# A change to a kernel

A Trainium2 kernel in raw Bass. Each change is traced through the code before it is run; then its result is given, and at the end why.

## The inputs

The reference program's inputs, by name, type and shape:

~~~text
L0_attn_x: float32 [32, 256, 128]
L0_attn_norm_gamma: float32 [128]
L0_attn_norm_beta: float32 [128]
L0_attn_in_w: float32 [128, 768]
L0_attn_in_b: float32 [768]
L0_attn_conv_w: float32 [256, 1, 3]
L0_attn_conv_b: float32 [256]
L0_attn_A_log: float32 [256, 64]
L0_attn_B_p: float32 [256, 64]
L0_attn_C_p: float32 [256, 64]
L0_attn_D_p: float32 [256]
L0_attn_out_w: float32 [256, 128]
L0_attn_out_b: float32 [128]
L0_ffn_gate_w: float32 [16, 128]
L0_ffn_Wg: float32 [16, 256, 128]
L0_ffn_Wu: float32 [16, 256, 128]
L0_ffn_Wd: float32 [16, 128, 256]
L0_ffn_Ws_g: float32 [256, 128]
L0_ffn_Ws_u: float32 [256, 128]
L0_ffn_Ws_d: float32 [128, 256]
L1_attn_qkv_w: float32 [128, 384]
L1_attn_qkv_b: float32 [384]
L1_attn_gate_w: float32 [128, 128]
L1_attn_gate_b: float32 [128]
L1_attn_ln_g: float32 [128]
L1_attn_ln_b: float32 [128]
L1_ffn_gate_w: float32 [128, 8]
L1_ffn_gate_b: float32 [8]
L1_ffn_w1: float32 [8, 128, 512]
L1_ffn_b1: float32 [8, 512]
L1_ffn_w2: float32 [8, 512, 128]
L1_ffn_b2: float32 [8, 128]
L1_ffn_ws1: float32 [128, 512]
L1_ffn_bs1: float32 [512]
L1_ffn_ws2: float32 [512, 128]
L1_ffn_bs2: float32 [128]
L2_attn_W_dq: float32 [128, 32]
L2_attn_W_uq: float32 [32, 128]
L2_attn_W_dkv: float32 [128, 32]
L2_attn_W_uk: float32 [32, 128]
L2_attn_W_uv: float32 [32, 128]
L2_attn_W_o: float32 [128, 128]
L2_ffn_base_W: float32 [128, 128]
L2_ffn_base_b: float32 [128]
L2_ffn_shared_A: float32 [16, 128]
L2_ffn_shared_B: float32 [128, 16]
L2_ffn_routed_A: float32 [6, 16, 128]
L2_ffn_routed_B: float32 [6, 128, 16]
L2_ffn_router_W: float32 [6, 128]
L2_ffn_router_b: float32 [6]
L3_attn_W_in: float32 [128, 128]
L3_attn_b_in: float32 [128]
L3_attn_W_out: float32 [128, 128]
L3_attn_b_out: float32 [128]
L3_attn_decay: float32 []
L3_attn_mix: float32 []
L3_ffn_in_proj_w: float32 [384, 128]
L3_ffn_in_proj_b: float32 [384]
L3_ffn_out_proj_w: float32 [128, 128]
L3_ffn_out_proj_b: float32 [128]
L3_ffn_ln1_g: float32 [128]
L3_ffn_ln1_b: float32 [128]
L3_ffn_ln2_g: float32 [128]
L3_ffn_ln2_b: float32 [128]
L3_ffn_w_group: float32 [128, 4]
L3_ffn_b_group: float32 [4]
L3_ffn_w_expert: float32 [4, 128, 2]
L3_ffn_b_expert: float32 [4, 2]
L3_ffn_w1: float32 [8, 128, 256]
L3_ffn_b1: float32 [8, 256]
L3_ffn_w2: float32 [8, 256, 128]
L3_ffn_b2: float32 [8, 128]
~~~

## The kernel

This version passes the check below. Parts that the changes do not touch are left out, as marked.

~~~python
from contextlib import ExitStack, contextmanager
import concourse.bass as bass
from concourse import mybir
from concourse.alu_op_type import AluOpType as ALU
ACT = mybir.ActivationFunctionType
AX = mybir.AxisListType.X
F32 = mybir.dt.float32
BF16 = mybir.dt.bfloat16
I32 = mybir.dt.int32
ds = bass.ds
P = 128
NB, SEQ, D = 32, 256, 128
TPB = SEQ // P
NT = NB * TPB
UT = 4
U = UT * P
# ... lines 17 to 19 left out
CB = INNER // P
# ... lines 21 to 24 left out
NH, HD = 16, 8
# ... lines 26 to 46 left out
OFF, NPACK = {}, 0
# ... lines 48 to 113 left out
def build(nc, x_in, pack_in, maskb_in, w0_in, w1_in, w3_in, out, ktab, ychan, q_stack, k_stack, ones_rows, v_ones,
          m_parts, xs1, xs3, ys):
    ctx = ExitStack()
    with ctx:
# ... lines 118 to 122 left out
        def sb(name, shape, dt=F32, stack=ctx):
            return stack.enter_context(nc.sbuf_tensor(name, shape, dt))
        def bank(name, stack, n=1):
# ... lines 126 to 234 left out
        attns = {t: dict(
            {k: sig(f"{t}_{k}", n) for k, n in (
                ("s1", units), ("mx", units), ("mf", 1), ("ms", 3), ("ml", 1), ("mt", 1), ("mc", 1), ("mout", 16), ("min", 16),
                ("vp", 2), ("s2", NH), ("ex", NH), ("pv", 4), ("ev", 2), ("tu", 2), ("rec", 2), ("on", 2), ("ot", 1),
# ... lines 239 to 250 left out
        def count(dve, src, first, n, *written):
            dve.wait_ge(*written)
            for t in range(n):
                dve.bn_stats(bn6[:, ds(first + t, 1), :], src[:, ds(first + t, 1), :])
# ... lines 255 to 290 left out
        def norm_tiles(dve, done, dst, src, first, n, r, ready_to_write, extra=None):
# ... lines 292 to 294 left out
            for t in range(n):
                ins = dve.tensor_scalar(dst[:, t, :], src[:, ds(first + t, 1), :].rearrange("p o d -> p (o d)"),
                                        mean[:, ds(first + t, 1)], r[:, ds(first + t, 1)], ALU.subtract, ALU.mult)
# ... lines 298 to 304 left out
        SI, SJ = 8, SEQ // 8
        QUAD = P // 4
        rows_of = ((2, xs1), (1, xs3))
        with ExitStack() as st:
# ... lines 309 to 311 left out
            far = sb("k_far", [P, P, SI], stack=st)
# ... lines 313 to 318 left out
            k_ones = sb("k_ones", [3 * NH, SEQ], BF16, stack=st)
# ... lines 320 to 324 left out
            with nc.Block() as block:
                c0 = n_chain[0]
                @block.vector
                def _(dve):
# ... lines 329 to 338 left out
                    rates = rate[:, :].unsqueeze(2)
                    dve.tensor_tensor(far[:, :, :], rates.to_broadcast([P, P, SI]),
                                      c("tvec").rearrange("p (i j) -> p i j", j=SJ)[:, :, 0].unsqueeze(1).to_broadcast([P, P, SI]),
                                      ALU.mult).then_inc(k_spaced, 1)
                    dve.tensor_tensor(near[:, :, :], rates.to_broadcast([P, P, SJ]),
                                      c("tvec", 0, SJ).unsqueeze(1).to_broadcast([P, P, SJ]), ALU.mult).then_inc(k_spaced, 1)
                    dve.wait_ge(k_decayed, 1)
                    dve.wait_ge(k_gained, 1)
                    dve.tensor_tensor(far[:, :, :], far[:, :, :], gain[:, :].unsqueeze(2).to_broadcast([P, P, SI]), ALU.mult
# ... lines 348 to 358 left out
                def _(pe):
# ... lines 360 to 366 left out
                    half = at_col[:, :, :, :].rearrange("p b (h q) j -> p (b h) (q j)", h=2)
                    for n in range(2 * CB):
                        pe.matmul(ps_k[:, n, :], at_row[:, :, :].rearrange("p g i -> p (g i)"), half[:, n, :],
# ... lines 370 to 372 left out
                    for q in range(QUAD):
                        for g in range(4):
                            for b in range(CB):
                                rows = slice(NSTATE * b, NSTATE * (b + 1))
                                n, col = 2 * b + q // (QUAD // 2), q % (QUAD // 2) * SJ
                                ins = pe.matmul(ps_k[QUAD * g:QUAD * g + SI, n, col:col + SJ], far[rows, 4 * q + g, :],
                                                near[rows, 4 * q + g, :], start=False, stop=True, skip_group_check=True)
                    ins.then_inc(k_summed, 1)
                @block.scalar
                def _(act):
# ... lines 383 to 385 left out
                    act.activation(far[:, :, :], far[:, :, :], ACT.Exp, scale=-1.0).then_inc(k_decayed, 1)
# ... lines 387 to 405 left out
                def _(sp):
# ... lines 407 to 413 left out
                    for g in range(4):
                        to = bass.AP(ktab.tensor, ktab.offset + g * (P + SEQ) + P, [[SJ, SI], [4 * (P + SEQ), CB * QUAD], [1, SJ]])
                        sp.dma_start(to, ksb[QUAD * g:QUAD * g + SI, :, :].rearrange("p n (q j) -> p (n q) j", j=SJ)
# ... lines 417 to 421 left out
        with ExitStack() as st_u:
# ... lines 423 to 507 left out
            with ExitStack() as st:
# ... lines 509 to 511 left out
                SLOTS = 4
# ... lines 513 to 581 left out
        with ExitStack() as st:
# ... lines 583 to 594 left out
            with pool.loop_block(NU) as block:
# ... lines 596 to 632 left out
                def _(gp):
                    def biased(n, j, r):
                        gp.wait_ge(*c_grown.now(n, 1))
                        xs = x_res[:, ds(n * UT, UT), :]
                        gp.tensor_tensor(xs, xs, every_row("outb").unsqueeze(1).to_broadcast([P, UT, D]), ALU.add
# ... lines 638 to 684 left out
        def route(tag, src, weights, bias, n_out, logits, h_all=None, affine=None, fetch=None):
            fr, lg, kept, aff, put = routes[tag]
            S = 3
            with ExitStack() as st:
# ... lines 689 to 692 left out
                with pool.loop_block(NU) as block:
# ... lines 694 to 702 left out
                    def _(dve):
                        def normed(n, j, r):
# ... lines 705 to 711 left out
                            dve.tensor_tensor(nrm[j][:, :, :], nrm[j][:, :, :],
                                              affine[0].unsqueeze(1).to_broadcast([P, UT, D]), ALU.mult).then_inc(aff.sem, 1)
                            dve.wait_ge(*aff.now(n, 2))
                            dve.tensor_tensor(nrm[j][:, :, :], nrm[j][:, :, :],
                                              affine[1].unsqueeze(1).to_broadcast([P, UT, D]), ALU.add
                                              ).then_inc(fr.nrm.sem, 1)
                        def keep(n, j, r):
                            dve.wait_ge(*lg.now(n, 1))
                            to, got = logits[:, ds(n * UT, UT), :], ps_l[:, j, 0:UT * n_out].rearrange("p (t e) -> p t e", t=UT)
                            if bias is None:
                                ins = dve.tensor_copy(to, got)
                            else:
                                ins = dve.tensor_tensor(to, got, bias.unsqueeze(1).to_broadcast([P, UT, n_out]), ALU.add)
# ... lines 725 to 749 left out
        def softmax_rows(dve, lg, out_e, m, s, n):
            link(dve, dve.tensor_reduce(m, lg, AX, ALU.max))
            link(dve, dve.tensor_tensor(out_e, lg, m.unsqueeze(2).to_broadcast([P, NT, n]), ALU.subtract))
# ... lines 753 to 758 left out
        with ExitStack() as st_d:
# ... lines 760 to 762 left out
            with ExitStack() as st:
                mx = sb("d_max", [P, NT], stack=st)
# ... lines 765 to 773 left out
                with nc.Block() as block:
                    k0, p0 = n_chain[0], n_pe[0]
                    @block.vector
                    def _(dve):
                        link(dve, dve.memset(zero[:, :], 0.0))
                        softmax_rows(dve, score[:, :, :], score[:, :, :], mx[:, :], rs[:, :], E0)
                        link(dve, dve.tensor_tensor(score[:, :, :], score[:, :, :],
                                                    rs[:, :].unsqueeze(2).to_broadcast([P, NT, E0]), ALU.mult))
# ... lines 782 to 800 left out
                        for g in range(NG):
                            half = ps_p[:, g // 2, (g % 2) * SEQ:(g % 2 + 1) * SEQ]
                            link(dve, dve.tensor_copy(pv[:, g], half.rearrange("p (h b e) -> p h b e", h=TPB, b=8)))
# ... lines 804 to 823 left out
            SLOTS = E0 * CAP
            with ExitStack() as st_x:
                xg = sb("xg", [P, E0, NB, CAP], stack=st_x)
                with ExitStack() as st:
# ... lines 828 to 831 left out
                    with pool.loop_block(NB // S) as block:
                        @block.vector
                        def _(dve):
                            with dve.Fori(0, NB // S) as i:
                                for j in range(S):
                                    norm_tiles(dve, g_n, nrm[j], x_res, (i * S + j) * TPB, TPB, rstd,
                                               g_mm.last(i, j + 1))
                                    for h in range(TPB):
                                        pl = place[:, ds((i * S + j) * TPB + h, 1), :].rearrange("p o e -> p (o e)")
                                        ins = dve.tensor_tensor(hot[j][:, h], pl.unsqueeze(2).to_broadcast([P, E0, CAP]),
                                                                c("iota").unsqueeze(1).to_broadcast([P, E0, CAP]),
# ... lines 843 to 880 left out
                        def at(i, n):
                            return xe[:, ds(i * (2 * NB * CAP) + n * 512, 512)]
# ... lines 883 to 940 left out
                with ExitStack() as st:
# ... lines 942 to 953 left out
                    with pool.loop_block(NB) as block:
                        @block.vector
                        def _(dve):
                            def normed(n, j, r):
                                norm_tiles(dve, fr_f.nrm, nrm, x_res, n * TPB, TPB, rstd, fr_f.tps.last(n, 1))
                            def weighted(n, j, r):
                                dve.wait_ge(*f_pt.last(n, 2))
                                for h in range(TPB):
                                    pl = place[:, ds(n * TPB + h, 1), :].rearrange("p o e -> p (o e)")
                                    dve.tensor_tensor(hot[:, h], pl.unsqueeze(2).to_broadcast([P, E0, CAP]),
                                                      c("iota").unsqueeze(1).to_broadcast([P, E0, CAP]),
                                                      ALU.is_equal).then_inc(f_h0.sem, 1)
                                for h in range(TPB):
                                    dve.wait_ge(*f_h0.now(n, h + 1))
                                    sc = score[:, ds(n * TPB + h, 1), :].rearrange("p o e -> p (o e)")
                                    dve.tensor_tensor(hot[:, h], hot[:, h], sc.unsqueeze(2).to_broadcast([P, E0, CAP]),
# ... lines 970 to 1192 left out
        def sorted_experts(tag, sel, weight, src, xs, w, w_in, f_dim, func, normed=None):
# ... lines 1194 to 1201 left out
            with ExitStack() as st:
# ... lines 1203 to 1207 left out
                with ExitStack() as sta:
# ... lines 1209 to 1220 left out
                    with nc.Block() as block:
# ... lines 1222 to 1227 left out
                        def _(dve):
# ... lines 1229 to 1240 left out
                            link(dve, dve.tensor_tensor(step_of[:, :, :],
                                                        cum[:, :, NT - 1].unsqueeze(2).to_broadcast([P, n_exp, NT]),
                                                        edge[:, :].unsqueeze(1).to_broadcast([P, n_exp, NT]), ALU.is_gt))
# ... lines 1244 to 1251 left out
                            link(dve, dve.tensor_tensor(loc[:, :, :], loc[:, :, :],
                                                        base[:, :].unsqueeze(1).to_broadcast([P, NT, n_exp]), ALU.add))
# ... lines 1254 to 1261 left out
                            link(dve, dve.tensor_tensor(past[:, :, :],
                                                        c("tvec", 0, n_tiles).unsqueeze(2).to_broadcast([P, n_tiles, n_exp - 1]),
                                                        tend[:, 0:n_exp - 1].unsqueeze(1).to_broadcast([P, n_tiles, n_exp - 1]),
# ... lines 1265 to 1404 left out
                with ExitStack() as ste:
# ... lines 1406 to 1431 left out
                    with pool.loop_block(n_tiles) as block:
# ... lines 1433 to 1446 left out
                        def _(dve):
# ... lines 1448 to 1454 left out
                            def step(n, j, r, ahead, now, behind):
# ... lines 1456 to 1459 left out
                                if ahead and j % 4 == 3:
                                    m, rm = next_of(j, r, 1)
                                    g = m // 4
                                    to = xt[:, 4 * g:4 * g + 4, D + 1]
                                    for half in (2 * g, 2 * g + 1):
                                        dve.wait_ge(*e_load[half].now(rm, 16))
                                    dve.wait_ge(*e_key.now(rm, g - 1))
                                    dve.scalar_tensor_tensor(empty[g][:, :], to, float(spare),
# ... lines 1468 to 1472 left out
                                    dve.tensor_tensor(key[g][:, :], empty[g][:, :], to, ALU.add).then_inc(e_key.sem, 1)
# ... lines 1474 to 1537 left out
        def collect(tag, choices, acc):
            loads, adds = collects[tag]
            S = len(loads)
            with ExitStack() as st:
                CT = 2 * UT
                steps = NT // CT // S
                got = [sb(f"{tag}_got{j}", [P, choices, CT, D], stack=st) for j in range(S)]
                of_choice = [ys[k * NB * SEQ:(k + 1) * NB * SEQ, :].rearrange("(p t) d -> p t d", p=P) for k in range(choices)]
                with pool.loop_block(steps) as block:
                    @block.sync
                    def _(sp):
                        with sp.Fori(0, steps) as i:
                            for j in range(S):
                                sp.wait_ge(*adds[j].last(i, choices))
                                for k in range(choices):
                                    sp.dma_start(got[j][:, k], of_choice[k][:, ds((i * S + j) * CT, CT), :]
                                                 ).then_inc(loads[j].sem, 16)
                    @block.vector
                    def _(dve):
                        with dve.Fori(0, steps) as i:
                            for k in range(choices):
                                for j in range(S):
# ... lines 1560 to 1563 left out
                                    dve.tensor_tensor(xs_u, xs_u, got[j][:, k], ALU.add).then_inc(adds[j].sem, 1)
                            for j in range(S):
                                count(dve, acc, (i * S + j) * CT, CT, *adds[j].now(i, choices))
        def pick(dve, sel, lg, m, w3, n):
            link(dve, dve.tensor_reduce(m, lg, AX, ALU.max))
            link(dve, dve.tensor_tensor(sel, lg, m.unsqueeze(2).to_broadcast([P, NT, n]), ALU.is_equal))
            rank = c("rank", 0, n).unsqueeze(1).to_broadcast([P, NT, n])
            link(dve, dve.tensor_tensor(sel, sel, rank, ALU.mult))
            link(dve, dve.tensor_reduce(w3, sel, AX, ALU.max))
            link(dve, dve.tensor_tensor(sel, sel, w3.unsqueeze(2).to_broadcast([P, NT, n]), ALU.is_equal))
        def over_tiles(v, n):
            return v.unsqueeze(2).to_broadcast([P, NT, n])
        stats(x_res)
        with ExitStack() as st1:
            h_all = sb("h_all1", [P, NT * P], stack=st1)
            s1, s2 = (sb(f"m1_sel{j}", [P, NT, E1], stack=st1) for j in range(2))
# ... lines 1580 to 1583 left out
            with ExitStack() as st:
                t1 = sb("m1_t", [P, NT], stack=st)
                with nc.Block() as block:
                    k0 = n_chain[0]
                    @block.vector
                    def _(dve):
                        pick(dve, s1[:, :, :], lg[:, :, :], m1[:, :], t1[:, :], E1)
                        link(dve, dve.scalar_tensor_tensor(lg[:, :, :], s1[:, :, :], -BIG, lg[:, :, :], ALU.mult, ALU.add))
# ... lines 1592 to 1602 left out
            sorted_experts("e1", (s1[:, :, :], s2[:, :, :]), (m1[:, :], m2[:, :]), x_res, xs1, w, w1_in, F1, ACT.Gelu,
# ... lines 1604 to 1607 left out
        SLOTS = 4
        VW = HD + 1
        def project(tag, src, w, buffers, load, keep=None, clear=False):
            fr, s = projections[tag]
            with ExitStack() as st:
# ... lines 1613 to 1618 left out
                v1 = [sb(f"{tag}_v{j}", [P, UT, NH, HD + 1], stack=st) for j in range(S)]
# ... lines 1620 to 1622 left out
                with pool.loop_block(NU) as block:
                    k_set = n_chain[0] + S
                    @block.vector
                    def _(dve):
# ... lines 1627 to 1642 left out
                        def split_on(n, j, r):
# ... lines 1644 to 1649 left out
                            to, got = v1[j][:, :, :, 0:HD], ps_v[:, 0, :].rearrange("p (t h e) -> p t h e", t=UT, h=NH)
                            if w["bv"] is None:
                                ins = dve.tensor_copy(to, got)
                            else:
                                bv = w["bv"].rearrange("p (h e) -> p h e", h=NH).unsqueeze(1).to_broadcast([P, UT, NH, HD])
                                ins = dve.tensor_tensor(to, got, bv, ALU.add)
                            ins.then_inc(s["vc"].sem, 1)
                        staggered(dve, NU, S, (0, normed), (2, split_on), (1, split))
                        if clear:
                            dve.wait_ge(loaded, 32)
                            link(dve, dve.tensor_copy(buffers["mskb"][:, :], buffers["msk"][:, :]))
                    if clear:
                        @block.gpsimd
                        def _(gp):
                            for u in range(SLOTS):
                                gp.memset(buffers["sk"][u][:, :, :], 0.0).then_inc(cleared, 1)
                                gp.memset(buffers["sq"][u][:, :, :], 0.0).then_inc(cleared, 1)
                    if keep is not None:
                        @block.gpsimd
                        def _(gp):
                            def kept(n, j, r):
                                gp.wait_ge(*fr.nrm.now(n, 1))
                                gp.tensor_tensor(keep[0][:, ds(n * UT, UT), :], nrm[j][:, :, :],
                                                 keep[1].unsqueeze(1).to_broadcast([P, UT, D]), ALU.add
# ... lines 1674 to 1712 left out
                    def _(sp):
                        sp.wait_ge(chained, k_set)
                        def store(n, j, r):
                            sp.wait_ge(*s["lo"].now(n, 2))
                            row = 0
                            for i in range(3):
                                to = [d.rearrange("h e a t -> (h e) a t")[:, row:row + 3 - i, ds(n * U, U)]
                                      for d in (q_stack, k_stack)]
                                sp.dma_start(to[0], parts[j][:, 0, 0:3 - i, :]).then_inc(s["stored"][j].sem, 16)
                                sp.dma_start(to[1], parts[j][:, 1, i:i + 1, :].to_broadcast([P, 3 - i, U])
# ... lines 1723 to 1726 left out
                                         v1[j][:, :, :, :].rearrange("p t h e -> p t (h e)")
                                         ).then_inc(s["v_stored"][j].sem, 16)
                        if clear:
                            sp.dma_start(buffers["msk"][:, :], maskb_in).then_inc(loaded, 16)
                        staggered(sp, NU, S, (0, store))
                        if clear:
                            sp.wait_ge(cleared, 2 * SLOTS)
                            for u in range(SLOTS):
                                sp.dma_start(buffers["sk"][u][KR:KM, :, :], ones_rows).then_inc(ones_in, 16)
                        for j in range(SLOTS * SEQ // U):
                            sp.wait_ge(*s["stored"][j].now(0, PARTS))
                            sp.wait_ge(*s["v_stored"][j].now(0, 16))
                        for u in range(SLOTS):
                            load(sp, u, u, first_in[tag.replace("p", "h")][u])
                        for j in range(S):
                            last = len(range(j, NU, S)) - 1
                            sp.wait_ge(*s["stored"][j].now(last, PARTS))
                            sp.wait_ge(*s["v_stored"][j].now(last, 16))
        HG = 4
        GROUPS = NH // HG
        BLOCKS = GROUPS // 2
        def attend(tag, causal, dst, w, buffers, load):
            s = attns[tag]
            scale = HD ** -0.5
            SW = SEQ + P if causal else TPB * SEQ
            UNITS = s["mx"].per
            def at(name, b, k):
                return s[name].now(b, k)
            def head(h):
                g, j = h // HG, h % HG
                return 8 * (g // 2) + 2 * j + g % 2
            with ExitStack() as st:
                sq, sk, mskb = (buffers[n] for n in ("sq", "sk", "mskb"))
                vb = [sb(f"{tag}_vb{u}", [P, TPB, NH, VW], stack=st) for u in range(SLOTS)]
                vp = [sb(f"{tag}_vp{n}", [P, TPB, NH, 32], stack=st) for n in range(2)]
                nm = [sb(f"{tag}_nm{n}", [P, NH, TPB], stack=st) for n in range(2)]
                mpart = sb(f"{tag}_mpart", [P, TPB, 3, NH], BF16, stack=st)
                mrest = sb(f"{tag}_mrest", [P, TPB, NH], stack=st)
                mT = sb(f"{tag}_mT", [3 * NH, SEQ], BF16, stack=st)
                pt = [sb(f"{tag}_pt{n}", [P, HG, SW], stack=st) for n in range(2)]
                sums = [sb(f"{tag}_sums{n}", [P, SEQ], stack=st) for n in range(BLOCKS)]
                rec = sb(f"{tag}_rec", [P, TPB, 8], stack=st)
                on = sb(f"{tag}_on", [P, TPB, NH, HD], stack=st)
# ... lines 1770 to 1777 stand in the diff
                ps_mf = bank(f"{tag}_ps_m", st)
                ps_o, ps_m = ps_of[:, 0, 0:SEQ], ps_mf[:, 0, 0:SEQ]
                def run(eng, step):
                    for b in range(-2, 1):
                        step(b, b % SLOTS, b // SLOTS, first=True, turn=b >= -1, body=b >= 0, tail=False)
                    with eng.Fori(0, (NB - 4) // SLOTS) as i:
                        for v in range(1, SLOTS + 1):
                            step(i * SLOTS + v, v % SLOTS, i + v // SLOTS, first=True, turn=True, body=True, tail=True)
                    for b in range(NB - 3, NB + 1):
                        step(b, b % SLOTS, b // SLOTS, first=b + 2 < NB, turn=b + 1 < NB, body=b < NB, tail=True)
                def ahead(u, r, n):
                    return (u + n) % SLOTS, r + (u + n) // SLOTS
                with pool.loop_block(NB) as block:
                    k_set = n_chain[0] + 4
                    @block.sync
                    def _(sp):
                        def load_values(b, u, up):
                            sp.dma_start(vb[u][:, :, :, :].rearrange("p t h e -> p t (h e)"),
                                         v_ones[ds(b * TPB, TPB)].rearrange("t p w -> p t w")).then_inc(up, 16)
                        def step(b, u, r, first, turn, body, tail):
                            if first and tail and not (isinstance(b, int) and b + 3 >= NB):
                                sp.wait_ge(*at("pv", b, 0))
                                slot = ahead(u, r, 3)[0]
                                load(sp, b + 3, slot, s["loaded"][slot].sem)
                                load_values(b + 3, slot, s["loaded"][slot].sem)
                            if turn:
                                sp.wait_ge(*at("mc", b + 1, 1))
                                sp.wait_ge(*at("min", b + 1, 0))
                                sp.dma_start(m_parts.rearrange("a h t -> (a h) t"), mT[:, :]).then_inc(s["mout"].sem, 16)
                                sp.wait_ge(*at("mout", b + 1, 16))
                                sp.dma_start(sq[ahead(u, r, 1)[0]][KR:KM, :, :], m_parts).then_inc(s["min"].sem, 16)
                        for b in range(SLOTS):
                            load_values(b, b, first_v[tag])
                        run(sp, step)
                    @block.vector
                    def _(dve):
                        for n in range(2):
                            link(dve, dve.memset(vp[n][:, :, :, :], 0.0))
                        link(dve, dve.memset(zero[:, :], 0.0))
                        link(dve, dve.tensor_copy(identb[:, :], ident))
                        def maximum(b, u, k):
                            n = u % 2
                            dve.wait_ge(*at("s1", b, k + 1))
                            if k == 0:
                                dve.wait_ge(*at("ml", b, -1))
                            pair = ps_1[:, 2 * (k % 2):2 * (k % 2) + 2, :]
                            if not causal:
# ... lines 1825 to 1835 stand in the diff
                            dve.wait_ge(*at("tu", b, k + 1))
                            dve.wait_ge(*at("on", b, k))
                            dve.reciprocal(rec[:, :, :], tv[:, :, :, HD]).then_inc(s["rec"].sem, 1)
                            dve.wait_ge(*at("rec", b, k + 1))
                            if k == 0:
                                dve.wait_ge(*at("ot", b, 0))
                            dve.tensor_tensor(on[:, :, 8 * k:8 * (k + 1), :], tv[:, :, :, 0:HD],
                                              rec[:, :, :].unsqueeze(3).to_broadcast([P, TPB, 8, HD]), ALU.mult
                                              ).then_inc(s["on"].sem, 1)
                        def added(b):
                            dve.wait_ge(*at("out", b, 1))
                            xd = dst[:, ds(b * TPB, TPB), :]
                            dve.tensor_tensor(xd, xd, ps_m.rearrange("p (t d) -> p t d", t=TPB), ALU.add
# ... lines 1849 to 1855 stand in the diff
                                if k == UNITS - 1 and tail:
# ... lines 1857 to 1866 stand in the diff
                    @block.gpsimd
                    def _(gp):
                        gp.wait_ge(chained, k_set)
# ... lines 1870 to 1876 stand in the diff
                            gp.tensor_tensor(mrest[:, :, :], neg, mpart[:, :, 0, :], ALU.subtract).then_inc(done.sem, 1)
                            gp.wait_ge(*at("ms", b, 2))
                            gp.tensor_tensor(mpart[:, :, 1, :], mrest[:, :, :], none, ALU.add).then_inc(done.sem, 1)
                            gp.wait_ge(*at("ms", b, 3))
                            gp.tensor_tensor(mpart[:, :, 2, :], mrest[:, :, :], mpart[:, :, 1, :], ALU.subtract
                                             ).then_inc(s["ml"].sem, 1)
                        def spread_values(b, u, r):
                            n = u % 2
                            if isinstance(b, int) and b < SLOTS:
                                gp.wait_ge(first_v[tag], 16 * SLOTS)
                            else:
                                gp.wait_ge(*s["loaded"][u].last(r, 64))
                            for half in range(2):
                                heads = slice(half, NH, 2)
                                gp.tensor_tensor(vp[n][:, :, heads, 16 * half:16 * half + VW], vb[u][:, :, heads, :],
                                                 zero[:, 0:1].unsqueeze(2).unsqueeze(3).to_broadcast([P, TPB, NH // 2, VW]), ALU.add
                                                 ).then_inc(s["vp"].sem, 1)
                        def step(b, u, r, first, turn, body, tail):
                            if turn:
                                nxt = ahead(u, r, 1)
                                split_max(b + 1, nxt[0] % 2)
                                if tail:
                                    gp.wait_ge(*at("pv", b, 0))
                                spread_values(b + 1, *nxt)
                        run(gp, step)
                    @block.tensor
                    def _(pe):
                        pe.wait_ge(chained, k_set)
                        pe.wait_ge(ones_in, 16 * SLOTS)
                        def unit_free(b, u, r, k):
                            if k == 0 and isinstance(b, int) and b < SLOTS:
                                pe.wait_ge(first_in[tag][u], 48)
                                if b == 2:
                                    pe.wait_ge(first_in[tag][3], 48)
                            elif k == 0:
                                pe.wait_ge(*s["loaded"][u].last(r, 64))
                            pe.wait_ge(*at("mx", b, k - 1))
                        def pair_scores(b, u, r, k):
                            unit_free(b, u, r, k)
                            for h in (2 * k, 2 * k + 1):
                                for q in range(TPB):
# ... lines 1918 to 1964 stand in the diff
                                                    start=True, stop=True)
                            ins.then_inc(s["s2"].sem, 1)
                        def weigh(b, u, g):
                            pe.wait_ge(*at("ex", b, HG * (g + 1)))
                            if g % 2 == 0:
                                pe.wait_ge(*at("ev", b, g // 2))
                            if g == 0:
                                pe.wait_ge(*at("vp", b, 2))
                            for t in range(TPB):
                                q0 = t * P if causal else 0
                                for j in range(HG):
                                    ins = pe.matmul(ps_o[32 * j:32 * (j + 1), q0:], vp[u % 2][:, t, head(HG * g + j), :],
                                                    pt[g % 2][:, j, t * SEQ:(t + 1) * SEQ - q0],
                                                    start=(g % 2 == 0 and t == 0), stop=(g % 2 == 1 and t == TPB - 1),
                                                    skip_group_check=True)
                            ins.then_inc(s["pv"].sem, 1)
                        def turn_sums(b, k):
                            pe.wait_ge(*at("ev", b, k + 1))
                            for q in range(TPB):
                                ins = pe.transpose(ps_m[:, q * P:(q + 1) * P], sums[k][:, q * P:(q + 1) * P], ident)
                            ins.then_inc(s["tu"].sem, 1)
                        def turn_max(b):
                            pe.wait_ge(*at("ml", b, 1))
                            for q in range(TPB):
                                ins = pe.matmul(ps_m[0:3 * NH, q * P:(q + 1) * P],
                                                mpart[:, q, :, :].rearrange("p a h -> p (a h)"), identb[:, :], start=True, stop=True)
                            ins.then_inc(s["mt"].sem, 1)
                        def turn_out(b):
                            pe.wait_ge(*at("on", b, BLOCKS))
                            for q in range(TPB):
                                ins = pe.transpose(ps_m[:, q * P:(q + 1) * P],
                                                   on[:, q, :, :].rearrange("p h e -> p (h e)"), ident)
                            ins.then_inc(s["ot"].sem, 1)
                        def project_out(b):
                            pe.wait_ge(*at("otc", b, 1))
                            for t in range(TPB):
                                ins = pe.matmul(ps_m[:, t * D:(t + 1) * D], oT[:, t * P:(t + 1) * P], w["o"], start=True, stop=True)
                            ins.then_inc(s["out"].sem, 1)
                        def step(b, u, r, first, turn, body, tail):
                            later = ahead(u, r, 2)
                            for h in range(NH):
                                g, j = h // HG, h % HG
                                if body:
                                    scores(b, u, h)
                                if j == 2:
                                    if g and body:
# ... lines 2011 to 2017 stand in the diff
                                if h == 5 and turn:
                                    if tail:
                                        pe.wait_ge(*at("on", b - 1, 1))
# ... lines 2021 to 2032 stand in the diff
                        run(pe, step)
                    @block.scalar
                    def _(act):
                        def weights(b, h):
                            g, j = h // HG, h % HG
                            act.wait_ge(*at("s2", b, h + 1))
                            if j == 0:
                                act.wait_ge(*at("pv", b, g - 1))
                            act.activation(pt[g % 2][:, j, :], ps_2[:, h % 2, 0:SW], ACT.Exp, scale=scale).then_inc(s["ex"].sem, 1)
                        def keep_sums(b, k):
                            act.wait_ge(*at("pv", b, 2 * k + 2))
                            act.wait_ge(*at("tu", b, k - 1))
                            act.activation(sums[k][:, :], ps_o, ACT.Copy).then_inc(s["ev"].sem, 1)
                        def step(b, u, r, first, turn, body, tail):
                            for h in range(NH):
                                if body:
                                    weights(b, h)
                                if h == 3 and tail:
                                    keep_sums(b - 1, 1)
                                if h == 5 and turn:
                                    act.wait_ge(*at("mt", b + 1, 1))
                                    act.wait_ge(*at("mout", b + 1, 0))
                                    act.activation(mT[:, :], ps_m[0:3 * NH, :], ACT.Copy).then_inc(s["mc"].sem, 1)
                                if h == 11 and body:
                                    keep_sums(b, 0)
                                if h == 12 and tail:
                                    act.wait_ge(*at("ot", b - 1, 1))
                                    act.wait_ge(*at("out", b - 1, 0))
                                    act.activation(oT[:, :], ps_m, ACT.Copy).then_inc(s["otc"].sem, 1)
                        run(act, step)
        stats(x_res)
        heads_in = dict(
            sq=[sb(f"h_sq{u}", [P, NH, SEQ], BF16) for u in range(SLOTS)],
            sk=[sb(f"h_sk{u}", [P, NH, SEQ], BF16) for u in range(SLOTS)])
        stm = ExitStack()
        heads_in["msk"] = sb("h_msk", [P, 3 * P], stack=stm)
        heads_in["mskb"] = sb("h_mskb", [P, 3 * P], BF16, stack=stm)
        def load_heads(sp, b, u, up):
            cols = ds(b * SEQ, SEQ)
            sp.dma_start(heads_in["sq"][u][0:KR, :, :], q_stack.rearrange("h e a t -> (e a) h t")[:, :, cols]).then_inc(up, 16)
            sp.dma_start(heads_in["sk"][u][0:KR, :, :], k_stack.rearrange("h e a t -> (e a) h t")[:, :, cols]).then_inc(up, 16)
            sp.dma_start(heads_in["sq"][u][KR:KM, :, :], heads_in["sk"][0][64:64 + KM - KR, :, :]).then_inc(up, 16)
        with ExitStack() as st2:
            w_qkv = sb("w_qkv2", [P, 3, D], stack=st2)
            with ExitStack() as st:
                w_turned = sb("w_turned2", [64, D], stack=st)
                ps_w = bank("w_ps2", st, 4)
                with nc.Block() as block:
                    k0, p0 = n_chain[0], n_pe[0]
                    @block.tensor
                    def _(pe):
# ... lines 2084 to 2086 left out
                        for n, name in ((1, "wuk"), (2, "wuv")):
                            first = OFF[name][0]
                            ins = pe.matmul(ps_w[:, 1 + n, 0:D], w_turned[32:64, :], pack[32:64, first:first + D],
# ... lines 2090 to 2103 left out
        with ExitStack() as st2:
# ... lines 2105 to 2108 left out
            with ExitStack() as st:
                s1, s2, ex = (sb(f"m2_sel{j}", [P, NT, E2], stack=st) for j in range(3))
                m1, m2, t1 = (sb(f"m2_t{j}", [P, NT], stack=st) for j in range(3))
                with nc.Block() as block:
                    k0 = n_chain[0]
                    @block.vector
                    def _(dve):
# ... lines 2116 to 2118 left out
                        pick(dve, s1[:, :, :], lg[:, :, :], m1[:, :], t1[:, :], E2)
                        link(dve, dve.scalar_tensor_tensor(lg[:, :, :], s1[:, :, :], -BIG, lg[:, :, :], ALU.mult, ALU.add))
                        pick(dve, s2[:, :, :], lg[:, :, :], m2[:, :], t1[:, :], E2)
                        link(dve, dve.tensor_tensor(s1[:, :, :], s1[:, :, :], s2[:, :, :], ALU.add))
                        link(dve, dve.tensor_tensor(s1[:, :, :], s1[:, :, :], ex[:, :, :], ALU.mult))
                        link(dve, dve.tensor_reduce(t1[:, :], s1[:, :, :], AX, ALU.add))
                        link(dve, dve.tensor_scalar(t1[:, :], t1[:, :], 1e-6, None, ALU.add))
                        link(dve, dve.reciprocal(t1[:, :], t1[:, :]))
                        link(dve, dve.tensor_tensor(comb[:, :, 0:E2], s1[:, :, :], over_tiles(t1[:, :], E2), ALU.mult))
# ... lines 2128 to 2131 left out
            with ExitStack() as st:
# ... lines 2133 to 2139 left out
                with pool.loop_block(NU) as block:
                    k_set = n_chain[0] + S
                    @block.vector
                    def _(dve):
                        for j in range(S):
                            link(dve, dve.memset(hw[j][:, :, :], 1.0))
                        def combined(n, j, r):
                            dve.wait_ge(*m_h.now(n, 1))
                            dve.wait_ge(*m_tr.ago(n, 1, S))
                            for t in range(UT):
                                cw = comb[:, ds(n * UT + t, 1), :].rearrange("p o e -> p (o e)")
                                ins = dve.tensor_tensor(
                                    hw[j][:, t, 0:RA].rearrange("p (e r) -> p e r", r=R2),
                                    ps_a[:, j, t * P:t * P + RA].rearrange("p (e r) -> p e r", r=R2),
                                    cw.unsqueeze(2).to_broadcast([P, E2 + 1, R2]), ALU.mult)
# ... lines 2155 to 2199 left out
        with ExitStack() as st:
# ... lines 2201 to 2211 left out
            with pool.loop_block(NU) as block:
# ... lines 2213 to 2245 left out
                def _(gp):
                    def biased(n, j, r):
                        gp.wait_ge(*fr_s.nrm.now(n, 1))
                        xs = x_res[:, ds(n * UT, UT), :]
                        gp.tensor_tensor(xs, xs, every_row("bout3").unsqueeze(1).to_broadcast([P, UT, D]), ALU.add
# ... lines 2251 to 2285 left out
        with ExitStack() as st3:
# ... lines 2287 to 2332 left out
            with ExitStack() as st:
# ... lines 2334 to 2337 left out
                with pool.loop_block(NU) as block:
                    k_sink = n_chain[0] + 1
                    @block.gpsimd
                    def _(gp):
                        def shift(n, j, r):
                            xs = x_res[:, ds(n * UT, UT), :]
                            gp.tensor_tensor(xs, xs, c("b2").unsqueeze(1).to_broadcast([P, UT, D]), ALU.add).then_inc(z_s.sem, 1)
                        staggered(gp, NU, S, (0, shift))
                    @block.vector
                    def _(dve):
                        link(dve, dve.scalar_tensor_tensor(sink[:, :], mean[:, :], -1.0, rstd[:, :], ALU.mult, ALU.mult))
                        def finish(n, j, r):
                            dve.wait_ge(*z_n.now(n, 1))
                            dve.tensor_tensor(fin[j][:, :, :], fin[j][:, :, :], c("g2").unsqueeze(1).to_broadcast([P, UT, D]),
# ... lines 2352 to 2377 left out
def kernel(**inputs):
# ... lines 2379 to 2470 left out
    ktab = nc.dram_tensor("ktab", (INNER, P + SEQ), F32).ap()
    ychan = nc.dram_tensor("ychan", (INNER, NB, SEQ), F32).ap()
    q_stack, k_stack = (nc.dram_tensor(n, (NH, HD, 6, NB * SEQ), BF16).ap() for n in ("q_stack", "k_stack"))
    ones_rows = nc.dram_tensor("ones_rows", (3, NH, SEQ), BF16).ap()
    v_ones = nc.dram_tensor("v_ones", (NT, P, NH * (HD + 1)), F32).ap()
    m_parts = nc.dram_tensor("m_parts", (3, NH, SEQ), BF16).ap()
# ... lines 2477 to 2481 left out
~~~

## The check

Each version is built for the chip and then run in the instruction-level simulator with its race detector on. The run must end, and the outputs must be finite and agree with the reference within bounds. A version can fail by a data race, a semaphore race, a deadlock, NaN or inf, wrong values, a read of memory that it has not written, or a refusal by the build. The simulator fills memory that was never written with NaN and refuses most reads of bytes that still belong to an earlier tile.

## Change 1, to the kernel above

~~~diff
--- before.py
+++ after.py
@@ -1770,8 +1770,6 @@
                 oT = sb(f"{tag}_oT", [P, SEQ], stack=st)
                 identb = sb(f"{tag}_identb", [P, P], BF16, stack=st)
                 zero = sb(f"{tag}_zero", [P, 1], stack=st)
-                if causal:
-                    far = [sb(f"{tag}_far{n}", [P, NH], stack=st) for n in range(2)]
                 ps_1 = bank(f"{tag}_ps_1", st, 4)
                 ps_2 = bank(f"{tag}_ps_2", st, 2)
                 ps_of = bank(f"{tag}_ps_o", st)
@@ -1825,11 +1823,11 @@
                                 to, got = nm[n][:, 2 * k:2 * k + 2, :], pair.rearrange("p o (q c) -> p o q c", q=TPB)
                             elif k % 3 != 1:
                                 h0 = 8 * (k // 3) + HG * (k % 3 // 2)
-                                to = nm[n][:, h0:h0 + HG, :].rearrange("p h q -> p q h")
-                                got = pair.rearrange("p o (h c) -> p o h c", h=HG)
+                                to = nm[n][:, h0:h0 + HG, 1].rearrange("p (o h) -> p o h", o=2)
+                                got = pair.rearrange("p o (h c) -> p o h c", c=SEQ)
                             else:
-                                to = far[n][:, 8 * (k // 3):8 * (k // 3) + 8].rearrange("p (o h) -> p o h", o=2)
-                                got = pair.rearrange("p o (h c) -> p o h c", h=HG)
+                                to = nm[n][:, 8 * (k // 3):8 * (k // 3) + 8, 0].rearrange("p (o h) -> p o h", o=2)
+                                got = pair.rearrange("p o (h c) -> p o h c", c=P)
                             dve.tensor_reduce(to, got, AX, ALU.max, negate=True).then_inc(s["mx"].sem, 1)
                         def norm(b, k):
                             tv = ps_m.rearrange("p (q h e) -> p q h e", q=TPB, e=16)
@@ -1849,7 +1847,7 @@
                                               ).then_inc(s["x"].sem, 1)
                         def step(b, u, r, first, turn, body, tail):
                             for k in range(UNITS):
-                                if k == (0 if causal else 1) and tail:
+                                if k == 1 and tail:
                                     norm(b - 1, 0)
                                 if k == (3 if causal else 4) and tail:
                                     norm(b - 1, 1)
@@ -1857,10 +1855,6 @@
                                     added(b - 1)
                                 if first:
                                     maximum(b + 2, u, k)
-                            if first and causal:
-                                dve.wait_ge(*at("mx", b + 2, UNITS))
-                                dve.tensor_tensor(nm[u % 2][:, :, 1], nm[u % 2][:, :, 1], far[u % 2][:, :], ALU.min
-                                                  ).then_inc(s["mf"].sem, 1)
                             if tail:
                                 count(dve, dst, (b - 1) * TPB, TPB, *at("x", b - 1, 1))
                         run(dve, step)
@@ -1870,7 +1864,7 @@
                         def split_max(b, n):
                             neg, done = nm[n][:, :, :].rearrange("p h q -> p q h"), s["ms"]
                             none = zero[:, 0:1].unsqueeze(2).to_broadcast([P, TPB, NH])
-                            gp.wait_ge(*(at("mf", b, 1) if causal else at("mx", b, UNITS)))
+                            gp.wait_ge(*at("mx", b, UNITS))
                             gp.wait_ge(*at("mt", b, 0))
                             gp.tensor_tensor(mpart[:, :, 0, :], neg, none, ALU.add).then_inc(done.sem, 1)
                             gp.wait_ge(*at("ms", b, 1))
@@ -1918,47 +1912,56 @@
                                     ins = pe.matmul(ps_1[:, h % 4, q * SEQ:(q + 1) * SEQ], sq[u][:, h, q * P:(q + 1) * P],
                                                     sk[u][:, h, :], start=True, stop=True)
                             ins.then_inc(s["s1"].sem, 1)
-                        def near_scores(b, u, r, half, part, q):
+                        def late_scores(b, u, r, half, part, bank):
                             k = 3 * half + 2 * part
-                            if q == 0:
+                            if bank == 0:
                                 unit_free(b, u, r, k)
+                            o = ps_1[:, 2 * (k % 2) + bank, :].rearrange("p (h c) -> p h c", c=SEQ)
+                            for j in range(2):
+                                h = 8 * half + HG * part + 2 * bank + j
+                                pe.matmul(o[:, j, :], sq[u][:, h, P:2 * P], sk[u][:, h, :], start=(j == 0), stop=False,
+                                          skip_group_check=True)
+                            ins = pe.matmul(o[:, :, P:2 * P], mskb[:, 0:P], mskb[:, P:2 * P].unsqueeze(1).to_broadcast([P, 2, P]),
+                                            start=False, stop=True, skip_group_check=True)
+                            if bank == 1:
+                                ins.then_inc(s["s1"].sem, 1)
+                        def early_scores(b, u, r, half, bank):
+                            k = 3 * half + 1
+                            if bank == 0:
+                                unit_free(b, u, r, k)
+                            o = ps_1[:, 2 * (k % 2) + bank, :].rearrange("p (h c) -> p h c", c=P)
                             for j in range(HG):
-                                h = 8 * half + HG * part + j
-                                o = ps_1[:, 2 * (k % 2) + q, j * P:(j + 1) * P]
-                                pe.matmul(o, sq[u][:, h, q * P:(q + 1) * P], sk[u][:, h, q * P:(q + 1) * P], start=True, stop=False)
-                                ins = pe.matmul(o, mskb[:, 0:P], mskb[:, P:2 * P], start=False, stop=True)
-                            if q == TPB - 1:
+                                h = 8 * half + HG * bank + j
+                                pe.matmul(o[:, j, :], sq[u][:, h, 0:P], sk[u][:, h, 0:P], start=(j == 0), stop=False,
+                                          skip_group_check=True)
+                            ins = pe.matmul(o[:, :, :], mskb[:, 0:P], mskb[:, P:2 * P].unsqueeze(1).to_broadcast([P, HG, P]),
+                                            start=False, stop=True, skip_group_check=True)
+                            if bank == 1:
                                 ins.then_inc(s["s1"].sem, 1)
-                        def far_scores(b, u, r, half):
-                            k = 3 * half + 1
-                            unit_free(b, u, r, k)
-                            for j in range(8):
-                                h = 8 * half + j
-                                ins = pe.matmul(ps_1[:, 2 * (k % 2) + j // HG, j % HG * P:(j % HG + 1) * P],
-                                                sq[u][:, h, P:2 * P], sk[u][:, h, 0:P], start=True, stop=True)
-                            ins.then_inc(s["s1"].sem, 1)
                         def max_scores(b, u, r, h):
                             if not causal:
                                 if h % HG == 0 or h % HG == HG - 1:
                                     pair_scores(b, u, r, 2 * (h // HG) + (h % HG) // 3)
                                 return
                             half, i = h // 8, h % 8
-                            if i == 0 or i == 3:
-                                near_scores(b, u, r, half, 0, i // 3)
-                            if i == 4:
-                                far_scores(b, u, r, half)
+                            if i == 0 or i == 1:
+                                late_scores(b, u, r, half, 0, i)
+                            if i == 3 or i == 4:
+                                early_scores(b, u, r, half, i - 3)
                             if i == 5 or i == 7:
-                                near_scores(b, u, r, half, 1, (i - 5) // 2)
+                                late_scores(b, u, r, half, 1, (i - 5) // 2)
                         def scores(b, u, h):
                             if h == 0:
                                 pe.wait_ge(*at("min", b, 16))
                             pe.wait_ge(*at("ex", b, h - 1))
                             o, hd = ps_2[:, h % 2, :], head(h)
                             if causal:
-                                pe.matmul(o[:, 0:SEQ], sk[u][:, hd, 0:P], sq[u][:, hd, :], start=True, stop=False)
-                                pe.matmul(o[:, 0:P], mskb[:, 0:P], mskb[:, 2 * P:3 * P], start=False, stop=True)
-                                pe.matmul(o[:, SEQ:SW], sk[u][:, hd, P:2 * P], sq[u][:, hd, P:], start=True, stop=False)
-                                ins = pe.matmul(o[:, SEQ:SW], mskb[:, 0:P], mskb[:, 2 * P:3 * P], start=False, stop=True)
+                                pe.matmul(o[:, 0:SEQ], sk[u][:, hd, 0:P], sq[u][:, hd, :], start=True, stop=False, skip_group_check=True)
+                                pe.matmul(o[:, SEQ:SW], sk[u][:, hd, P:2 * P], sq[u][:, hd, P:], start=False, stop=False,
+                                          skip_group_check=True)
+                                ins = pe.matmul(o.rearrange("p (t q) -> p t q", q=SEQ)[:, :, 0:P], mskb[:, 0:P],
+                                                mskb[:, 2 * P:3 * P].unsqueeze(1).to_broadcast([P, 2, P]),
+                                                start=False, stop=True, skip_group_check=True)
                             else:
                                 for t in range(TPB):
                                     ins = pe.matmul(o[:, t * SEQ:(t + 1) * SEQ], sk[u][:, hd, t * P:(t + 1) * P], sq[u][:, hd, :],
@@ -2011,7 +2014,7 @@
                                         weigh(b, u, g - 1)
                                     if not g and tail:
                                         weigh(b - 1, (u - 1) % SLOTS, GROUPS - 1)
-                                if h == 1 and tail:
+                                if h == 2 and tail:
                                     if not (isinstance(b, int) and b < 2):
                                         pe.wait_ge(*at("x", b - 2, 1))
                                     turn_sums(b - 1, 0)
@@ -2021,12 +2024,12 @@
                                     elif body:
                                         pe.wait_ge(*at("mc", b, 1))
                                     turn_max(b + 1)
-                                if h == 7 and tail:
+                                if h == 8 and tail:
                                     pe.wait_ge(*(at("mc", b + 1, 1) if turn else at("on", b - 1, 1)))
                                     turn_sums(b - 1, 1)
                                 if h == 11 and tail:
                                     turn_out(b - 1)
-                                if h == 13 and tail:
+                                if h == 14 and tail:
                                     project_out(b - 1)
                                 if first:
                                     max_scores(b + 2, *later, h)
~~~

### Trace

1. The hunks in order.
 - Allocation: the two causal `far` tiles go; SBUF shrinks.
 - `maximum`: causal units with k%3 != 1 write `nm[n][:, h0:h0+HG, 1]` from `c=SEQ`; units with k%3 == 1 write `nm[n][..., 0]` from `c=P`.
 - DVE `step`: `norm(b - 1, 0)` moves to k == 1; the wait on `mx`, the `ALU.min` and the `mf` increment go.
 - `split_max`: waits `at("mx", b, UNITS)` in both modes.
 - PE: `late_scores` and `early_scores` replace near and far; one mask matmul per `ps_1` bank with a broadcast moving operand; `scores` does the same on `ps_2`.
 - PE `step`: `turn_sums` moves from h 1 to 2 and from 7 to 8, `project_out` from 13 to 14.

2. Shapes in `late_scores`. A bank holds 512 fp32, as `c=P` with four heads implies. `o` is [128, 2, 256]; each matmul has lhsT `sq[u][:, h, P:2 * P]` (128 columns) and rhs `sk[u][:, h, :]` (256). The mask writes `o[:, :, P:2 * P]`, 2 x 128, from `mskb[:, P:2 * P]` broadcast to [128, 2, 128]. In `early_scores` `o` is [128, 4, 128] and the mask has 4 x 128 = 512 columns, exactly the moving limit and one bank. All operands are BF16 in SBUF, the output is in PSUM, and partitions come from dim 0 alone. Legal.

3. Do the start flags lose a partial sum? In `late_scores`, j=0 has start=True and clears the written-bits of the whole bank in all four quadrants, since M is 128. It writes columns 0..255. j=1 has start=False onto columns 256..511, whose bits are clear, so it overwrites. The mask then meets set bits on 128..255 and 384..511 and adds. The Trainium skill (PSUM page) gives exactly this idiom: first_mm only on the first matmul in the bank, later groups on disjoint columns. In `early_scores`, j=0 clears, j=1..3 overwrite disjoint 128-column blocks, and the mask adds to all 512. The lack of a stop on columns 0..127 and 256..383 changes nothing on the chip, since last_mm behaves as 0x0, and each of these matmuls carries `skip_group_check=True`.

4. `scores`: `o` is a 512-column bank of `ps_2`, SW = 384. The first matmul starts over 0..255; the second, start=False, overwrites 256..383. `o.rearrange(... q=SEQ)[:, :, 0:P]` names columns 0..127 and 256..383: key tile 0 against query tile 0, and key tile 1 against query tile 1. Those are the two blocks the removed lines masked. Columns 128..255 stay unmasked, as before. `weights` reads 0..383, all written.

5. Does the new maximum cover the same scores? Query tile 1 formerly took the minimum of the negated diagonal maximum and the negated `far` maximum. Now unit k=0, 2, 3 or 5 reduces 256 keys at once: tile 0 unmasked, tile 1 masked. Query tile 0 needs key tile 0 only, masked, which units 1 and 4 give.
 Head indices: late unit k=2 has h0 = 4, and `to` as (o h) with o=2 gives 4 + 2*o + h; PE wrote h = 8*half + 4*part + 2*bank + j = 4 + 2*bank + j. Unit 5 gives 12..15 both ways. Early unit 4 gives 8 + 4*o + h against 8 + 4*bank + j. Outputs are [128,2,2] and [128,2,4], matching the reductions of [128,2,2,256] and [128,2,4,128]. Across six units every `nm[n][:, h, q]` is written once: 4 units x 4 heads for q=1, 2 x 8 for q=0. No byte of `nm` stays unwritten.

6. Without `mf`, is `nm` complete when GpSimd reads it? Each reduce does `.then_inc(s["mx"].sem, 1)`, and the causal path has units 0..5, so UNITS is 6 and `at("mx", b, UNITS)` means all six for b. The increments come from one engine on completion. The write-after-read runs through `dve.wait_ge(*at("ml", b, -1))` at k == 0: splits up to b-2, the last user of that parity, have finished. The `ml` increment follows `ms` waits that cover both reads of `neg`. The removed DVE wait ordered only the removed minimum. No remaining printed line waits on `mf`. Closed.

7. `ps_1` reuse. `unit_free` runs at bank 0 and waits `mx(b, k-1)`, so unit k-2, the previous user of pair k%2, has been reduced. Unit 0 waits on mx(b,-1), which covers unit 4 of the previous b, pair 0; six is even, so the parity holds. Bank 1 is in the same pair, so it needs no second wait. `s1` rises only after bank 1's mask matmul, and matmuls complete in program order, so DVE never reads a bank that PE is writing.
 At b=-2, unit 0 belongs to b=0 and waits `first_in[0]`; at b=NB-3 it is the last unit set, 31, and takes the `loaded` branch; later steps have first=False.

8. Deadlock, a middle step b. PE: unit 0 at h 0-1, unit 1 at 3-4, unit 2 at 5 and 7, unit 3 at 8-9, unit 4 at 11-12, unit 5 at 13 and 15. DVE: max0, norm0, max1, max2, norm1, max3, max4, added, max5, count.
 - max0 needs s1 at h=1; norm0 needs `tu(b-1,1)` from h=2. PE reaches h=2 without anything from this DVE step: unit 0 needs unit 4 of the previous set.
 - h=2: `weigh(b-1,3)` now precedes `turn_sums(b-1,0)`. It needs ex(b-1,16), from ACT's previous step; `turn_sums` needs ev(b-1,1), from ACT h=11 of step b-1.
 - h=3 needs the previous set's max5, after added(b-2), whose `out` came at h=14 of step b-1.
 - h=5 waits on(b-1,1), norm0: its inputs were issued at h=1 and h=2. Unit 2 then needs max0.
 - h=8: `turn_sums(b-1,1)` needs mc(b+1,1) and ev(b-1,2). ACT does both by its h=5, from weigh at h=2 and turn_max at h=5. Unit 3 after it needs max1, fed at h=4.
 - norm1 needs max2 (s1 at h=7) and tu from h=8, before h=11 waits on(b-1,2). Unit 4 needs max2, unit 5 needs max3 (h=9, after norm1).
 - h=14 waits otc, produced after ACT's weights 12 with `ot` from h=11. Weights 12 needs pv(b,2), from h=10. `added` follows max4 (s1 at h=12) and needs `out` from h=14; max5 needs h=15.
 No cycle.

9. Edges of the moved steps. At b=1, `turn_sums(0,0)` at h=2 overwrites `ps_m` holding turn_max(1): `scores(1,0)` waited `min(1,16)`, whose DMA chain follows mc(1,1), so ACT's copy is done. At b=NB-1, turn is false and h=8 waits on(b-1,1), so norm0's `ps_m` read is over. At b=NB, h=2 still does weigh and `turn_sums`, and DVE runs norm at k=1 with first=False. `turn_sums(b-1,0)` waits x(b-2,1), so `added` has read `ps_m`.

10. `sq` rows KR:KM for b+1 are overwritten by SP after mc(b+1,1), which follows ml and all six reduces, so all late and early reads of that slot are done. SP's refill of slot b-1 waits pv(b,0), after the last `scores` of b-1, and late reads of the new block wait on `loaded`.

11. Weighing. No fault follows from any step. The riskiest new access is the start=False write into the second half of a bank, closed by `start=(j == 0)` clearing the whole bank first; next is the moved PE order, closed by the walk in step 8. What remains is the builder's view of a zero-step moving operand, on which the Trainium skill states no prohibition. The forecast is a pass.

Verdict before the run: it passes the check (chance of passing: 90 in 100).

### Result

The version passed the check. It also gave the right result on a Trainium2 chip.

## Why change 1 passed

A near version produced NaN or inf:

~~~text
NonfiniteError: dt.float32@h2_ps_2_set:[[1024, 128], [1, 384]]_acted has 8 nonfinite elements, 0.016276041666666664%
~~~

From that version to this one:

~~~diff
--- before.py
+++ after.py
@@ -1920,5 +1920,5 @@
                             for j in range(2):
                                 h = 8 * half + HG * part + 2 * bank + j
-                                pe.matmul(o[:, j, :], sq[u][:, h, P:2 * P], sk[u][:, h, :], start=True, stop=False,
+                                pe.matmul(o[:, j, :], sq[u][:, h, P:2 * P], sk[u][:, h, :], start=(j == 0), stop=False,
                                           skip_group_check=True)
                             ins = pe.matmul(o[:, :, P:2 * P], mskb[:, 0:P], mskb[:, P:2 * P].unsqueeze(1).to_broadcast([P, 2, P]),
@@ -1933,5 +1933,5 @@
                             for j in range(HG):
                                 h = 8 * half + HG * bank + j
-                                pe.matmul(o[:, j, :], sq[u][:, h, 0:P], sk[u][:, h, 0:P], start=True, stop=False,
+                                pe.matmul(o[:, j, :], sq[u][:, h, 0:P], sk[u][:, h, 0:P], start=(j == 0), stop=False,
                                           skip_group_check=True)
                             ins = pe.matmul(o[:, :, :], mskb[:, 0:P], mskb[:, P:2 * P].unsqueeze(1).to_broadcast([P, HG, P]),
@@ -1958,5 +1958,5 @@
                             if causal:
                                 pe.matmul(o[:, 0:SEQ], sk[u][:, hd, 0:P], sq[u][:, hd, :], start=True, stop=False, skip_group_check=True)
-                                pe.matmul(o[:, SEQ:SW], sk[u][:, hd, P:2 * P], sq[u][:, hd, P:], start=True, stop=False,
+                                pe.matmul(o[:, SEQ:SW], sk[u][:, hd, P:2 * P], sq[u][:, hd, P:], start=False, stop=False,
                                           skip_group_check=True)
                                 ins = pe.matmul(o.rearrange("p (t q) -> p t q", q=SEQ)[:, :, 0:P], mskb[:, 0:P],
~~~

The riskiest place is several column groups sharing one PSUM bank. By the skill's PSUM page, a matmul with first_mm clears the written-bits, not the data, of the whole 2 KiB bank on each quadrant it writes. A later matmul without it adds where the bit is set and overwrites where it is clear. `start=(j == 0)` in both new score functions, and `start=False` on `o[:, SEQ:SW]`, leave one clear at the head of each bank. Every block then has set bits when the shared mask matmul arrives, so the mask adds.

In the near version the last start=True cleared the earlier blocks' bits. The mask then replaced their scores: keys P to 2P of each bank's first head in `late_scores`, heads j=0 to 2 in `early_scores`, columns 0 to 127 in `scores`.

The message names an activated `h2_ps_2` view of 128 x 384 values, which is the causal SW; 8 of 49152 is its 0.01628%. Likely the tile-1 maximum missed a head's diagonal scores, while columns 256 to 383 kept them, and Exp overflowed. The message does not name the columns.

The kernel before the change also cleared a bank more than once (four times in `near_scores`, twice in `scores`), but there each mask matmul followed its own block's start before the next start.

The trace in hindsight. Step 3 decided it: it recounted the clears, overwrites and adds per bank, and step 4 did the same for `ps_2`. Step 6's six units is inferred, because `UNITS = s["mx"].per` takes its value from a left-out definition; the unit numbers 0 to 5 that `late_scores` and `early_scores` form over two halves support it. The pass settles step 11's open doubt: the builder and simulator accept the broadcast moving operand, and the separate chip run gave the right result too. It also agrees with step 8's finding of no cycle after the moved `turn_sums` and `project_out`.

To carry over. When per-block mask matmuls on the same quadrants of one PSUM bank are merged into one that follows all the blocks, check that only the first matmul of that bank on those quadrants has start=True. Any later start on those quadrants clears the bits of earlier blocks, and the mask then overwrites them.
